# Pre-normalised two-layer graph attention network with MLP and residual

A Trainium2 kernel in Tile, and a series of changes to it. Each change is traced through the code, then its result is given.

The kernel normalises `x`, multiplies by `W1`, and for each of 49 node tiles stores feature rows in a DRAM `table`, attention terms in `state` and the self-loop contribution in `acc`. The sorted edges form 98 chunks of 1024; for each chunk `gather` fetches source rows by indirect DMA, `along` broadcasts destinations and source scores, `greatest` updates the running maxima of two node tiles on VectorE, and `add` rescales and accumulates through one-hot matmuls in PSUM. These four stages are staggered over loop iterations, and a `tc.For_i` pair handles any chunk that spans more than two node tiles. `aggregated` divides by the denominator and feeds the second layer, then the MLP and the residual sum. Tile orders the engines by each tile's readers and writers, and the rotating pool slots bound how far the stages run ahead.

## The reference

~~~python
import numpy as np
import jax
import jax.numpy as jnp
def _softmax(x, axis=-1):
    return jax.nn.softmax(x, axis=axis)
def _gelu(x):
    return jax.nn.gelu(x, approximate=True)
def _silu(x):
    return jax.nn.silu(x)
def _sigmoid(x):
    return jax.nn.sigmoid(x)
def _layernorm(x, axis=-1, eps=1e-05):
    m = jnp.mean(x, axis=axis, keepdims=True)
    v = jnp.var(x, axis=axis, keepdims=True)
    return (x - m) / jnp.sqrt(v + eps)
def _scatter_add(tgt, idx, src, axis=0):
    return tgt.at[idx].add(src)
def _segment_sum(src, seg, n):
    return jax.ops.segment_sum(src, seg, n)
kernel_name = 'mk_gnn_preln_d1_gnn_r8_1a2732'
def setup_inputs(seed: int=0):
    np.random.seed(seed)
    _w = jnp.asarray
    def _rec_inputs():
        import jax
        import jax.numpy as jnp
        _gk = jax.random.key(seed)
        x = -0.0001394 + 0.9999 * jax.random.normal(jax.random.fold_in(_gk, 1), (6250, 768), jnp.float32)
        src = jax.random.randint(jax.random.fold_in(_gk, 2), (100000,), 0, 6250, jnp.int32)
        dst = jax.random.randint(jax.random.fold_in(_gk, 3), (100000,), 0, 6250, jnp.int32)
        _o = jnp.argsort(dst, stable=True)
        src = src[_o]
        dst = dst[_o]
        return (x, src, dst)
    x, src, dst = _rec_inputs()
    def _L0_gnn_setup():
        import jax, jax.numpy as jnp
        import numpy as np
        N = 6250
        E = 200000
        IN_DIM = 768
        HID = 256
        OUT_DIM = 768
        HEADS = 4
        NEG_SLOPE = 0.2
        def gat_conv(x, src, dst, W, a_src, a_dst, bias, heads):
            n = x.shape[0]
            h = (x @ W).reshape(n, heads, -1)
            alpha_s = (h * a_src[None]).sum(-1)
            alpha_d = (h * a_dst[None]).sum(-1)
            e = jax.nn.leaky_relu(alpha_s[src] + alpha_d[dst], NEG_SLOPE)
            m = jax.ops.segment_max(e, dst, num_segments=n)
            e = jnp.exp(e - m[dst])
            denom = jax.ops.segment_sum(e, dst, num_segments=n)
            alpha = e / (denom[dst] + 1e-16)
            out = jax.ops.segment_sum(h[src] * alpha[:, :, None], dst, num_segments=n)
            return out.reshape(n, -1) + bias
        key = jax.random.key(seed)
        ks = jax.random.split(key, 12)
        C1 = HID // HEADS
        x = jax.random.normal(ks[0], (N, IN_DIM), dtype=jnp.float32)
        edge_index = jax.random.randint(ks[1], (2, E), 0, N, dtype=jnp.int64)
        sc = lambda f: 1.0 / np.sqrt(f)
        W1 = jax.random.normal(ks[2], (IN_DIM, HEADS * C1), jnp.float32) * sc(IN_DIM)
        a_src1 = jax.random.normal(ks[3], (HEADS, C1), jnp.float32) * sc(C1)
        a_dst1 = jax.random.normal(ks[4], (HEADS, C1), jnp.float32) * sc(C1)
        b1 = jnp.zeros((HEADS * C1,), jnp.float32)
        W2 = jax.random.normal(ks[5], (HID, HID), jnp.float32) * sc(HID)
        a_src2 = jax.random.normal(ks[6], (1, HID), jnp.float32) * sc(HID)
        a_dst2 = jax.random.normal(ks[7], (1, HID), jnp.float32) * sc(HID)
        b2 = jnp.zeros((HID,), jnp.float32)
        Wm1 = jax.random.normal(ks[8], (HID, HID), jnp.float32) * sc(HID)
        bm1 = jnp.zeros((HID,), jnp.float32)
        Wm2 = jax.random.normal(ks[9], (HID, OUT_DIM), jnp.float32) * sc(HID)
        bm2 = jnp.zeros((OUT_DIM,), jnp.float32)
        return {'x': x, 'edge_index': edge_index, 'W1': W1, 'a_src1': a_src1, 'a_dst1': a_dst1, 'b1': b1, 'W2': W2, 'a_src2': a_src2, 'a_dst2': a_dst2, 'b2': b2, 'Wm1': Wm1, 'bm1': bm1, 'Wm2': Wm2, 'bm2': bm2}
    _L0_gnn_all = _L0_gnn_setup()
    _L0_gnn_in = {k: v for k, v in _L0_gnn_all.items() if k in ('W1', 'a_src1', 'a_dst1', 'b1', 'W2', 'a_src2', 'a_dst2', 'b2', 'Wm1', 'bm1', 'Wm2', 'bm2')}
    del _L0_gnn_all
    return {'x': x, 'src': src, 'dst': dst, 'L0_gnn_W1': _L0_gnn_in['W1'], 'L0_gnn_a_src1': _L0_gnn_in['a_src1'], 'L0_gnn_a_dst1': _L0_gnn_in['a_dst1'], 'L0_gnn_b1': _L0_gnn_in['b1'], 'L0_gnn_W2': _L0_gnn_in['W2'], 'L0_gnn_a_src2': _L0_gnn_in['a_src2'], 'L0_gnn_a_dst2': _L0_gnn_in['a_dst2'], 'L0_gnn_b2': _L0_gnn_in['b2'], 'L0_gnn_Wm1': _L0_gnn_in['Wm1'], 'L0_gnn_bm1': _L0_gnn_in['bm1'], 'L0_gnn_Wm2': _L0_gnn_in['Wm2'], 'L0_gnn_bm2': _L0_gnn_in['bm2']}
def reference(x, src, dst, L0_gnn_W1, L0_gnn_a_src1, L0_gnn_a_dst1, L0_gnn_b1, L0_gnn_W2, L0_gnn_a_src2, L0_gnn_a_dst2, L0_gnn_b2, L0_gnn_Wm1, L0_gnn_bm1, L0_gnn_Wm2, L0_gnn_bm2):
    import jax
    import jax.numpy as jnp
    def _L0_gnn_ref(x, edge_index, W1, a_src1, a_dst1, b1, W2, a_src2, a_dst2, b2, Wm1, bm1, Wm2, bm2):
        import jax, jax.numpy as jnp
        import numpy as np
        N = 6250
        E = 200000
        IN_DIM = 768
        HID = 256
        OUT_DIM = 768
        HEADS = 4
        NEG_SLOPE = 0.2
        def gat_conv(x, src, dst, W, a_src, a_dst, bias, heads):
            n = x.shape[0]
            h = (x @ W).reshape(n, heads, -1)
            alpha_s = (h * a_src[None]).sum(-1)
            alpha_d = (h * a_dst[None]).sum(-1)
            e = jax.nn.leaky_relu(alpha_s[src] + alpha_d[dst], NEG_SLOPE)
            m = jax.ops.segment_max(e, dst, num_segments=n)
            e = jnp.exp(e - m[dst])
            denom = jax.ops.segment_sum(e, dst, num_segments=n)
            alpha = e / (denom[dst] + 1e-16)
            out = jax.ops.segment_sum(h[src] * alpha[:, :, None], dst, num_segments=n)
            return out.reshape(n, -1) + bias
        n = x.shape[0]
        loops = jnp.arange(n, dtype=edge_index.dtype)
        src = jnp.concatenate([edge_index[0], loops])
        dst = jnp.concatenate([edge_index[1], loops])
        h = gat_conv(x, src, dst, W1, a_src1, a_dst1, b1, HEADS)
        h = jax.nn.relu(h)
        h = gat_conv(h, src, dst, W2, a_src2, a_dst2, b2, 1)
        h = jax.nn.relu(h)
        h = jax.nn.relu(h @ Wm1 + bm1)
        return h @ Wm2 + bm2
    edge_index = jnp.stack([src, dst])
    h = jnp.maximum(_layernorm(x, axis=-1), 0.0)
    x = x + _L0_gnn_ref(h, edge_index, L0_gnn_W1, L0_gnn_a_src1, L0_gnn_a_dst1, L0_gnn_b1, L0_gnn_W2, L0_gnn_a_src2, L0_gnn_a_dst2, L0_gnn_b2, L0_gnn_Wm1, L0_gnn_bm1, L0_gnn_Wm2, L0_gnn_bm2)
    return x
~~~

## The kernel

This version passes the check below.

~~~python
from contextlib import ExitStack
import concourse.bass as bass
import concourse.tile as tile
from concourse import mybir
from concourse.bass import ds
from concourse.masks import make_identity
from concourse._compat import with_exitstack
F32 = mybir.dt.float32
BF16 = mybir.dt.bfloat16
I32 = mybir.dt.int32
AF = mybir.ActivationFunctionType
ALU = mybir.AluOpType
AX = mybir.AxisListType
ENG = mybir.EngineType
P = 128
N = 6250
E = 100000
IN_DIM = 768
HID = 256
OUT_DIM = 768
SLOPE = 0.2
EPS = 1e-5
BIG = 1e30
NT = -(-N // P)
NTP = NT + 1
TPC = 8
CH = P * TPC
NCH = -(-E // CH)
PAD_DST = 1 << 20
@with_exitstack
def kernel_body(
    ctx: ExitStack,
    tc: tile.TileContext,
    x: bass.AP,
    src_cols: bass.AP,
    dst_cols: bass.AP,
    dst_rows: bass.AP,
    W1: bass.AP,
    a_src1: bass.AP,
    a_dst1: bass.AP,
    b1: bass.AP,
    W2: bass.AP,
    a_src2: bass.AP,
    a_dst2: bass.AP,
    b2: bass.AP,
    Wm1: bass.AP,
    bm1: bass.AP,
    Wm2: bass.AP,
    bm2: bass.AP,
    out: bass.AP,
):
    nc = tc.nc
    KI = IN_DIM // P
    KH = HID // P
    def pool(name, bufs, **kw):
        return ctx.enter_context(tc.tile_pool(name=name, bufs=bufs, **kw))
    const = pool("const", 1)
    dram = pool("dram", 1, space=bass.MemoryType.DRAM)
    dram_as = pool("dram_as", 4, space=bass.MemoryType.DRAM)
    sm = pool("sm", 3)
    ps = pool("ps", 2, space=bass.MemoryType.PSUM)
    def bcast(src, n, off=0):
        return bass.AP(tensor=src.tensor, offset=src.offset + off, ap=[[0, P], [1, n]])
    ident = const.tile([P, P], F32, name="ident")
    make_identity(nc, ident)
    pidx = const.tile([P, 2], F32, name="pidx")
    nc.gpsimd.iota(pidx, pattern=[[P, 2]], base=0, channel_multiplier=1,
                   allow_small_or_imprecise_dtypes=True)
    iota2 = const.tile([P, 2 * P], F32, name="iota2")
    nc.gpsimd.iota(iota2, pattern=[[1, 2 * P]], base=0, channel_multiplier=0,
                   allow_small_or_imprecise_dtypes=True)
    first = const.tile([P, NTP], F32, name="first")
    nc.gpsimd.iota(first, pattern=[[P, NTP]], base=0, channel_multiplier=0,
                   allow_small_or_imprecise_dtypes=True)
    eps_c = const.tile([P, 1], F32, name="eps_c")
    nc.vector.memset(eps_c, EPS)
    att = {}
    for layer, s, d, b in ((1, a_src1, a_dst1, b1), (2, a_src2, a_dst2, b2)):
        for kind, v in (("s", s), ("d", d), ("b", b)):
            t = const.tile([P, HID], F32, name=f"att{layer}{kind}")
            nc.scalar.dma_start(t, bcast(v, HID))
            att[layer, kind] = t
    src_i = const.tile([P, NCH * TPC], I32, name="src_i")
    nc.scalar.dma_start(src_i, src_cols)
    dst_f = const.tile([P, NCH * TPC], F32, name="dst_f")
    once = ctx.enter_context(ExitStack())
    ones = once.enter_context(tc.tile_pool(name="once", bufs=1))
    dst_i = ones.tile([P, NCH * TPC], I32, name="dst_i")
    nc.scalar.dma_start(dst_i, dst_cols)
    nc.vector.tensor_copy(dst_f, dst_i)
    dri = ones.tile([NCH, CH], I32, name="dri")
    nc.scalar.dma_start(dri, dst_rows)
    drf = ones.tile([NCH, CH], F32, name="drf")
    nc.vector.tensor_copy(drf, dri)
    dstf_d = dram.tile([NCH, CH], F32, name="dstf_d")
    nc.scalar.dma_start(dstf_d, drf)
    ends = const.tile([P, 2], F32, name="ends")
    nc.vector.tensor_reduce(ends[:NCH, 0:1], drf, AX.X, ALU.min)
    real = ones.tile([NCH, CH], F32, name="real")
    nc.vector.tensor_scalar(real, drf, float(N - 1), None, ALU.min)
    nc.vector.tensor_reduce(ends[:NCH, 1:2], real, AX.X, ALU.max)
    ends_i = const.tile([P, 2], I32, name="ends_i")
    nc.vector.tensor_copy(ends_i[:NCH], ends[:NCH])
    ends_t = const.tile([P, 2], I32, name="ends_t")
    nc.vector.tensor_scalar(ends_t[:NCH], ends_i[:NCH], 7, None, ALU.arith_shift_right)
    lohi_d = dram.tile([NCH, 2], I32, name="lohi_d")
    nc.scalar.dma_start(lohi_d, ends_t[:NCH])
    lohi = const.tile([1, NCH, 2], I32, name="lohi")
    nc.scalar.dma_start(lohi, bass.AP(tensor=lohi_d.tensor, offset=lohi_d.offset,
                                      ap=[[0, 1], [2, NCH], [1, 2]]))
    span = const.tile([1, NCH], F32, name="span")
    nc.vector.tensor_sub(span, lohi[:, :, 1], lohi[:, :, 0])
    wide = const.tile([1, 1], F32, name="wide")
    nc.vector.tensor_reduce(wide, span, AX.X, ALU.max)
    more = const.tile([1, 1], I32, name="more")
    nc.vector.tensor_scalar(more, wide, 2.0, float(NCH), ALU.is_ge, ALU.mult)
    once.close()
    acc = const.tile([P, NTP, 4, HID // 4 + 1], F32, name="acc")
    nc.gpsimd.memset(acc[:, NT], 0.0)
    accf = acc.rearrange("p n h c -> p n (h c)")
    RW = 4 * (HID // 4 + 1)
    state = {}
    table = {}
    for layer, H in ((1, 4), (2, 1)):
        state[layer] = const.tile([P, NTP, 2, H], F32, name=f"state{layer}")
        nc.gpsimd.memset(state[layer][:, NT], 0.0)
        table[layer] = dram.tile([NT * P, HID + H], F32, name=f"table{layer}")
    def acc_view(H, sl):
        C = HID // H
        return accf[:, sl, :H * (C + 1)].rearrange("p n (h c) -> p n h c", h=H)
    def keep_nodes(wk, layer, H, i, h_ps):
        C = HID // H
        st = state[layer]
        row = wk.tile([P, HID + H], F32, name="row", tag="row")
        nc.scalar.activation(row[:, :HID], h_ps, AF.Copy)
        hv = h_ps.rearrange("p (h c) -> p h c", h=H)
        pr = wk.tile([P, 2, HID], F32, name="pr", tag="pr")
        nc.vector.tensor_mul(pr[:, 0], h_ps, att[layer, "s"])
        nc.vector.tensor_mul(pr[:, 1], h_ps, att[layer, "d"])
        nc.vector.tensor_reduce(st[:, i], pr.rearrange("p k (h c) -> p k h c", h=H), AX.X, ALU.add)
        nc.vector.tensor_copy(row[:, HID:], st[:, i, 0])
        av = acc_view(H, slice(i, i + 1))[:, 0]
        nc.scalar.activation(av[:, :, :C], hv, AF.Copy)
        nc.vector.memset(av[:, :, C:], 1.0)
        nc.sync.dma_start(table[layer][i * P:(i + 1) * P], row)
    def transposed(wk, t, k, name):
        o = wk.tile([P, k, P], F32, name=name, tag=name)
        for k0 in range(0, k, 4):
            n = min(4, k - k0)
            p = ps.tile([P, 4, P], F32, name="tp", tag="tp")
            for j in range(n):
                nc.tensor.transpose(p[:, j], t[:, (k0 + j) * P:(k0 + j + 1) * P], ident)
            nc.vector.tensor_copy(o[:, k0:k0 + n], p[:, :n])
        return o
    def load_x(xp, i):
        n = min(P, N - i * P)
        t = xp.tile([P, IN_DIM], F32, name="xt", tag="xt")
        if n < P:
            nc.vector.memset(t, 0.0)
        nc.sync.dma_start(t[:n], x[i * P:i * P + n])
        return t, n
    with tc.tile_pool(name="w1p", bufs=1) as wp, tc.tile_pool(name="x1", bufs=3) as xp, \
            tc.tile_pool(name="wk1", bufs=2) as wk:
        w1 = wp.tile([P, KI, HID], F32, name="w1")
        nc.sync.dma_start(w1, W1.rearrange("(k p) f -> p k f", p=P))
        for i in range(NT):
            xt, _ = load_x(xp, i)
            stats = sm.tile([P, 2, nc.vector.BN_STATS_DIM], F32, name="stats")
            for j in range(2):
                nc.vector.bn_stats(stats[:, j], xt[:, j * 384:(j + 1) * 384])
            mv = sm.tile([P, 2], F32, name="mv")
            nc.vector.bn_aggr(mv, stats)
            std = sm.tile([P, 1], F32, name="std")
            nc.scalar.activation(std, mv[:, 1:2], AF.Sqrt, bias=eps_c)
            rstd = sm.tile([P, 1], F32, name="rstd")
            nc.vector.reciprocal(rstd, std)
            shift = sm.tile([P, 1], F32, name="shift")
            nc.vector.tensor_scalar(shift, mv[:, 0:1], rstd, -1.0, ALU.mult, ALU.mult)
            xn = wk.tile([P, IN_DIM], F32, name="xn")
            nc.scalar.activation(xn, xt, AF.Relu, bias=shift, scale=rstd)
            xT = transposed(wk, xn, KI, "xT")
            h_ps = ps.tile([P, HID], F32, name="h_ps", tag="mm")
            for k in range(KI):
                nc.tensor.matmul(h_ps, xT[:, k], w1[:, k], start=(k == 0), stop=(k == KI - 1))
            keep_nodes(wk, 1, 4, i, h_ps)
    def gather(pools, layer, H, idx):
        gp, rows, eg = pools
        G = gp.tile([P, TPC, HID + H], F32, name="G", tag="G")
        for t in range(TPC):
            nc.gpsimd.indirect_dma_start(
                out=G[:, t], out_offset=None, in_=table[layer],
                in_offset=bass.IndirectOffsetOnAxis(ap=idx[:, t:t + 1], axis=0))
        s_ps = ps.tile([P, P], F32, name="s_ps", tag="tp")
        s_in = sm.tile([P, H, TPC], F32, name="s_in")
        nc.scalar.activation(s_in, G[:, :, HID:].rearrange("p t h -> p h t"), AF.Copy)
        nc.tensor.transpose(s_ps[:H * TPC], s_in.rearrange("p h t -> p (h t)"), ident)
        s_sb = sm.tile([H * TPC, P], F32, name="s_sb")
        nc.scalar.activation(s_sb, s_ps[:H * TPC], AF.Copy)
        s_d = dram_as.tile([H * TPC, P], F32, name="s_d", tag=f"s_d{layer}")
        nc.sync.dma_start(s_d, s_sb)
        return G, s_d
    def along(pools, H, s_d, drow_d):
        gp, rows, eg = pools
        drow = rows.tile([P, CH], F32, name="drow", tag="drow")
        nc.scalar.dma_start(drow, bcast(drow_d, CH))
        S = []
        for h in range(H):
            S.append(rows.tile([P, CH], F32, name="S", tag="S", bufs=5))
            nc.sync.dma_start(S[h], bcast(s_d, CH, h * CH))
        return drow, S
    def greatest(pools, layer, H, dcol, drow, S, b):
        gp, rows, eg = pools
        st = state[layer]
        base = sm.tile([P, 1], F32, name="base")
        nc.vector.tensor_copy(base, first[:, ds(b, 1)])
        nid = sm.tile([P, 2], F32, name="nid")
        nc.vector.tensor_scalar(nid, pidx, base, None, ALU.add)
        drel = sm.tile([P, TPC], F32, name="drel")
        nc.vector.tensor_scalar(drel, dcol, base, None, ALU.subtract)
        mask = eg.tile([P, 2, CH], F32, name="mask", tag="mask")
        pen = eg.tile([P, 2, CH], BF16, name="pen", tag="pen")
        for w in range(2):
            nc.vector.tensor_scalar(mask[:, w], drow, nid[:, w:w + 1], None, ALU.is_equal)
            nc.vector.tensor_scalar(pen[:, w], drow, nid[:, w:w + 1], -BIG, ALU.not_equal, ALU.mult)
        hot = eg.tile([P, TPC, 2 * P], F32, name="hot", tag="hot")
        for t in range(TPC):
            nc.vector.tensor_scalar(hot[:, t], iota2, drel[:, t:t + 1], None, ALU.is_equal)
        top = sm.tile([P, 2, H], F32, name="top")
        junk = eg.tile([P, CH], F32, name="junk", tag="junk", bufs=1)
        for h in range(H):
            for w in range(2):
                nc.vector.tensor_tensor_reduce(
                    out=junk, in0=pen[:, w], in1=S[h], scale=1.0, scalar=-BIG,
                    op0=ALU.add, op1=ALU.max, accum_out=top[:, w, h:h + 1])
        was = sm.tile([P, 2, 2, H], F32, name="was")
        nc.vector.tensor_copy(was, st[:, ds(b, 2)])
        new = sm.tile([P, 2, H], F32, name="new")
        nc.vector.tensor_max(new, was[:, :, 0], top)
        both = sm.tile([P, 2, 2, H], F32, name="both")
        nc.vector.tensor_add(both[:, :, 0], was[:, :, 0], was[:, :, 1])
        nc.vector.tensor_add(both[:, :, 1], new, was[:, :, 1])
        m = sm.tile([P, 2, 3, H], F32, name="m")
        bf = both.rearrange("p w k h -> p w (k h)")
        nc.vector.scalar_tensor_tensor(m[:, :, 0:2].rearrange("p w k h -> p w (k h)"),
                                       bf, SLOPE, bf, ALU.mult, ALU.max)
        nc.vector.tensor_copy(m[:, :, 2], was[:, :, 1])
        nc.vector.tensor_copy(st[:, ds(b, 2), 0], new)
        fall = sm.tile([P, 2, H], F32, name="fall")
        nc.vector.tensor_sub(fall, m[:, :, 0], m[:, :, 1])
        fade = sm.tile([P, 2, H], F32, name="fade")
        nc.scalar.activation(fade, fall, AF.Exp)
        return mask, hot, m, fade
    def add(pools, layer, H, G, mask, hot, m, fade, b):
        gp, rows, eg = pools
        C = HID // H
        e_ps = ps.tile([P, TPC, 2, H], F32, name="e_ps", tag="mm")
        for t in range(TPC):
            for w in range(2):
                nc.tensor.matmul(e_ps[:, t], mask[:, w, t * P:(t + 1) * P], m[:, w, 1:3],
                                 start=(w == 0), stop=(w == 1))
        z = sm.tile([P, TPC, H], F32, name="z")
        nc.vector.tensor_add(z, G[:, :, HID:], e_ps[:, :, 1])
        l = sm.tile([P, TPC, H], F32, name="l")
        nc.vector.scalar_tensor_tensor(l, z, SLOPE, z, ALU.mult, ALU.max)
        d = sm.tile([P, TPC, H], F32, name="d")
        nc.vector.tensor_sub(d, l, e_ps[:, :, 0])
        dn = sm.tile([P, TPC, H], F32, name="dn")
        nc.vector.tensor_scalar(dn, d, 0.0, None, ALU.min)
        wt = sm.tile([P, TPC, H], F32, name="wt")
        nc.scalar.activation(wt, dn, AF.Exp)
        hw = eg.tile([P, TPC, H, C + 1], F32, name="hw", tag="hw")
        if H == 1:
            for t in range(TPC):
                nc.scalar.activation(hw[:, t, 0, :C], G[:, t, :HID], AF.Copy, scale=wt[:, t])
        else:
            nc.vector.tensor_mul(hw[:, :, :, :C],
                                 G[:, :, :HID].rearrange("p t (h c) -> p t h c", h=H),
                                 wt.unsqueeze(3).to_broadcast([P, TPC, H, C]))
        nc.scalar.activation(hw[:, :, :, C], wt, AF.Copy)
        o_ps = ps.tile([P, 2, 512], F32, name="o_ps", tag="o")
        for w in range(2):
            for t in range(TPC):
                nc.tensor.matmul(o_ps[:, w, :H * (C + 1)], hot[:, t, w * P:(w + 1) * P],
                                 hw[:, t].rearrange("p h c -> p (h c)"),
                                 start=(t == 0), stop=(t == TPC - 1))
        kept = eg.tile([P, 2, RW], F32, name="kept", tag="kept")
        kv = kept[:, :, :H * (C + 1)].rearrange("p w (h c) -> p w h c", h=H)
        nc.vector.tensor_mul(kv, acc_view(H, ds(b, 2)),
                             fade.unsqueeze(3).to_broadcast([P, 2, H, C + 1]))
        nc.vector.tensor_add(accf[:, ds(b, 2), :H * (C + 1)], kept[:, :, :H * (C + 1)],
                             o_ps[:, :, :H * (C + 1)])
    def edges(layer, H):
        with tc.tile_pool(name=f"g{layer}", bufs=4) as gp, tc.tile_pool(name=f"rows{layer}", bufs=2) as rows, \
                tc.tile_pool(name=f"eg{layer}", bufs=2) as eg:
            edges_in((gp, rows, eg), layer, H)
    def edges_in(pools, layer, H):
        def first_tile(c):
            loads, (b,) = nc.values_load_multi_w_load_instructions(
                lohi[:, c, 0:1], engines=(ENG.DVE,), min_val=0, max_val=NT - 1, bass_reorder=False,
                skip_runtime_bounds_check_because="the node tiles were worked out from nodes' numbers")
            for ins in loads:
                tc.keep_in_program_order(ins)
            return b
        src_of = lambda c: src_i[:, c * TPC:(c + 1) * TPC]
        dst_of = lambda c: dst_f[:, c * TPC:(c + 1) * TPC]
        got, read, top, tiles = {}, {}, {}, {}
        for i in range(NCH + 3):
            a, r, g, d = i, i - 1, i - 2, i - 3
            if 0 <= g + 1 < NCH:
                tiles[g + 1] = first_tile(g + 1)
            if a < NCH:
                got[a] = gather(pools, layer, H, src_of(a))
            if 0 <= r < NCH:
                read[r] = along(pools, H, got[r][1], dstf_d[r:r + 1])
            if 0 <= g < NCH:
                top[g] = greatest(pools, layer, H, dst_of(g), *read.pop(g), tiles[g])
            if 0 <= d < NCH:
                add(pools, layer, H, got.pop(d)[0], *top.pop(d), tiles.pop(d))
        n_more = nc.values_load(more, min_val=0, max_val=NCH)
        with tc.For_i(0, n_more) as c:
            lo = nc.values_load(lohi[:, ds(c, 1), 0], min_val=0, max_val=NT - 1)
            hi = nc.values_load(lohi[:, ds(c, 1), 1], min_val=0, max_val=NT - 1)
            with tc.For_i(lo + 2, hi + 1, 2) as b_any:
                b = nc.s_assert_within(b_any, 2, NT - 1)
                idx = sm.tile([P, TPC], I32, name="idx")
                nc.sync.dma_start(idx, src_cols[:, ds(c * TPC, TPC)])
                di = sm.tile([P, TPC], I32, name="di")
                nc.sync.dma_start(di, dst_cols[:, ds(c * TPC, TPC)])
                df = sm.tile([P, TPC], F32, name="df")
                nc.vector.tensor_copy(df, di)
                G, s_d = gather(pools, layer, H, idx)
                drow, S = along(pools, H, s_d, dstf_d[ds(c, 1)])
                found = greatest(pools, layer, H, df, drow, S, b)
                add(pools, layer, H, G, *found, b)
    def aggregated(wk, layer, H, i):
        C = HID // H
        av = acc_view(H, slice(i, i + 1))[:, 0]
        den = sm.tile([P, H], F32, name="den", tag="den")
        nc.vector.tensor_scalar(den, av[:, :, C], 1e-16, None, ALU.add)
        rden = sm.tile([P, H], F32, name="rden", tag="rden")
        nc.vector.reciprocal(rden, den)
        o = wk.tile([P, HID], F32, name="o", tag="o")
        nc.vector.tensor_mul(o.rearrange("p (h c) -> p h c", h=H), av[:, :, :C],
                             rden.unsqueeze(2).to_broadcast([P, H, C]))
        ob = wk.tile([P, HID], F32, name="ob", tag="ob")
        nc.gpsimd.tensor_add(ob, o, att[layer, "b"])
        r = wk.tile([P, HID], F32, name="r", tag="r")
        nc.scalar.activation(r, ob, AF.Relu)
        return transposed(wk, r, KH, "rT")
    edges(1, 4)
    with tc.tile_pool(name="w2p", bufs=1) as wp, tc.tile_pool(name="wk2", bufs=3) as wk:
        w2 = wp.tile([P, KH, HID], F32, name="w2")
        nc.sync.dma_start(w2, W2.rearrange("(k p) f -> p k f", p=P))
        for i in range(NT):
            rT = aggregated(wk, 1, 4, i)
            h_ps = ps.tile([P, HID], F32, name="h_ps", tag="mm")
            for k in range(KH):
                nc.tensor.matmul(h_ps, rT[:, k], w2[:, k], start=(k == 0), stop=(k == KH - 1))
            keep_nodes(wk, 2, 1, i, h_ps)
    edges(2, 1)
    with tc.tile_pool(name="wmp", bufs=1) as wp, tc.tile_pool(name="x3", bufs=3) as xp, \
            tc.tile_pool(name="wk3", bufs=2) as wk:
        wm1 = wp.tile([P, KH, HID], F32, name="wm1")
        nc.scalar.dma_start(wm1, Wm1.rearrange("(k p) f -> p k f", p=P))
        wm2 = wp.tile([P, KH, OUT_DIM], F32, name="wm2")
        nc.scalar.dma_start(wm2, Wm2.rearrange("(k p) f -> p k f", p=P))
        bm1c = wp.tile([P, KH], F32, name="bm1c")
        with nc.allow_non_contiguous_dma(reason="256 numbers"):
            nc.scalar.dma_start(bm1c, bm1.rearrange("(k p) -> p k", p=P))
        bm2b = wp.tile([P, OUT_DIM], F32, name="bm2b")
        nc.scalar.dma_start(bm2b, bcast(bm2, OUT_DIM))
        for i in range(NT):
            xt, n = load_x(xp, i)
            xb = wk.tile([P, OUT_DIM], F32, name="xb")
            nc.gpsimd.tensor_add(xb, xt, bm2b)
            rT = aggregated(wk, 2, 1, i)
            m_ps = ps.tile([P, KH, P], F32, name="m_ps", tag="mm")
            for j in range(KH):
                for k in range(KH):
                    nc.tensor.matmul(m_ps[:, j], wm1[:, k, j * P:(j + 1) * P], rT[:, k],
                                     start=(k == 0), stop=(k == KH - 1))
            mT = wk.tile([P, KH, P], F32, name="mT")
            for j in range(KH):
                nc.scalar.activation(mT[:, j], m_ps[:, j], AF.Relu, bias=bm1c[:, j:j + 1])
            y_ps = ps.tile([P, 2, 512], F32, name="y_ps", tag="o")
            half = OUT_DIM // 2
            for s in range(2):
                for j in range(KH):
                    nc.tensor.matmul(y_ps[:, s, :half], mT[:, j], wm2[:, j, s * half:(s + 1) * half],
                                     start=(j == 0), stop=(j == KH - 1))
            y = wk.tile([P, 2, half], F32, name="y")
            nc.vector.tensor_add(y, xb.rearrange("p (s f) -> p s f", s=2), y_ps[:, :, :half])
            nc.sync.dma_start(out[i * P:i * P + n], y[:n].rearrange("p s f -> p (s f)"))
_WEIGHTS = ["W1", "a_src1", "a_dst1", "b1", "W2", "a_src2", "a_dst2", "b2", "Wm1", "bm1", "Wm2", "bm2"]
def kernel(**inputs):
    import numpy as np
    import concourse.bacc as bacc
    from concourse.bass_utils import run_bass_kernel_spmd
    pad = NCH * CH - E
    src = np.pad(np.asarray(inputs["src"]), (0, pad))
    dst = np.pad(np.asarray(inputs["dst"]), (0, pad), constant_values=PAD_DST)
    arrays = {
        "x": np.ascontiguousarray(inputs["x"]),
        "src_cols": np.ascontiguousarray(src.reshape(-1, P).T),
        "dst_cols": np.ascontiguousarray(dst.reshape(-1, P).T),
        "dst_rows": dst.reshape(NCH, CH),
    }
    for name in _WEIGHTS:
        arrays[name] = np.ascontiguousarray(inputs[f"L0_gnn_{name}"])
    arrays = {f"in_{name}": a for name, a in arrays.items()}
    nc = bacc.Bacc("TRN2", target_bir_lowering=False, num_devices=1)
    args = [nc.dram_tensor(name, a.shape, mybir.dt.from_np(a.dtype), kind="ExternalInput").ap()
            for name, a in arrays.items()]
    args.append(nc.dram_tensor("out_0", (N, OUT_DIM), F32, kind="ExternalOutput").ap())
    with tile.TileContext(nc) as tc:
        kernel_body(tc, *args)
    r = run_bass_kernel_spmd(nc, [arrays], core_ids=[0])
    return r.results[0]["out_0"]
~~~

## The check

Each version is built for the chip and then run in the instruction-level simulator with its race detector on. The run must end, and the outputs must be finite and agree with the reference within bounds. A version can fail by a data race (a PSUM bank conflict among them), a semaphore race, a deadlock, NaN or inf, wrong values, a read of memory that it has not written, or a refusal by the build. The simulator fills memory that was never written with NaN and refuses most reads of bytes that still belong to an earlier tile. Tile gives a tile its slot at its first write; tiles of one tag take their slots in the order in which the code first writes them, while other ready work may be reordered; a deadlock over slots is found when the kernel is built.

## Change 1, to the kernel above

~~~diff
--- before.py
+++ after.py
@@ -183,8 +183,10 @@
             for k in range(KI):
                 nc.tensor.matmul(h_ps, xT[:, k], w1[:, k], start=(k == 0), stop=(k == KI - 1))
             keep_nodes(wk, 1, 4, i, h_ps)
-    def gather(pools, layer, H, idx):
+    def chunk(pools, layer, H, idx, dcol, drow, b):
         gp, rows, eg = pools
+        C = HID // H
+        st = state[layer]
         G = gp.tile([P, TPC, HID + H], F32, name="G", tag="G")
         for t in range(TPC):
             nc.gpsimd.indirect_dma_start(
@@ -207,10 +209,6 @@
         for h in range(H):
             S.append(rows.tile([P, CH], F32, name="S", tag="S", bufs=5))
             nc.sync.dma_start(S[h], bcast(s_d, CH, h * CH))
-        return drow, S
-    def greatest(pools, layer, H, dcol, drow, S, b):
-        gp, rows, eg = pools
-        st = state[layer]
         base = sm.tile([P, 1], F32, name="base")
         nc.vector.tensor_copy(base, first[:, ds(b, 1)])
         nid = sm.tile([P, 2], F32, name="nid")
@@ -249,10 +247,6 @@
         nc.vector.tensor_sub(fall, m[:, :, 0], m[:, :, 1])
         fade = sm.tile([P, 2, H], F32, name="fade")
         nc.scalar.activation(fade, fall, AF.Exp)
-        return mask, hot, m, fade
-    def add(pools, layer, H, G, mask, hot, m, fade, b):
-        gp, rows, eg = pools
-        C = HID // H
         e_ps = ps.tile([P, TPC, 2, H], F32, name="e_ps", tag="mm")
         for t in range(TPC):
             for w in range(2):
@@ -294,6 +288,7 @@
                 tc.tile_pool(name=f"eg{layer}", bufs=2) as eg:
             edges_in((gp, rows, eg), layer, H)
     def edges_in(pools, layer, H):
+        rows = pools[1]
         def first_tile(c):
             loads, (b,) = nc.values_load_multi_w_load_instructions(
                 lohi[:, c, 0:1], engines=(ENG.DVE,), min_val=0, max_val=NT - 1, bass_reorder=False,
@@ -301,37 +296,29 @@
             for ins in loads:
                 tc.keep_in_program_order(ins)
             return b
-        src_of = lambda c: src_i[:, c * TPC:(c + 1) * TPC]
-        dst_of = lambda c: dst_f[:, c * TPC:(c + 1) * TPC]
-        got, read, top, tiles = {}, {}, {}, {}
-        for i in range(NCH + 3):
-            a, r, g, d = i, i - 1, i - 2, i - 3
-            if 0 <= g + 1 < NCH:
-                tiles[g + 1] = first_tile(g + 1)
-            if a < NCH:
-                got[a] = gather(pools, layer, H, src_of(a))
-            if 0 <= r < NCH:
-                read[r] = along(pools, H, got[r][1], dstf_d[r:r + 1])
-            if 0 <= g < NCH:
-                top[g] = greatest(pools, layer, H, dst_of(g), *read.pop(g), tiles[g])
-            if 0 <= d < NCH:
-                add(pools, layer, H, got.pop(d)[0], *top.pop(d), tiles.pop(d))
+        after = first_tile(0)
+        for c in range(NCH):
+            b = after
+            if c + 1 < NCH:
+                after = first_tile(c + 1)
+            drow = rows.tile([P, CH], F32, name="drow", tag="drow")
+            nc.scalar.dma_start(drow, bcast(dstf_d, CH, c * CH))
+            chunk(pools, layer, H, src_i[:, c * TPC:(c + 1) * TPC], dst_f[:, c * TPC:(c + 1) * TPC], drow, b)
         n_more = nc.values_load(more, min_val=0, max_val=NCH)
         with tc.For_i(0, n_more) as c:
             lo = nc.values_load(lohi[:, ds(c, 1), 0], min_val=0, max_val=NT - 1)
             hi = nc.values_load(lohi[:, ds(c, 1), 1], min_val=0, max_val=NT - 1)
             with tc.For_i(lo + 2, hi + 1, 2) as b_any:
                 b = nc.s_assert_within(b_any, 2, NT - 1)
+                drow = rows.tile([P, CH], F32, name="drow", tag="drow")
+                nc.scalar.dma_start(drow, bcast(dstf_d[ds(c, 1)], CH))
                 idx = sm.tile([P, TPC], I32, name="idx")
                 nc.sync.dma_start(idx, src_cols[:, ds(c * TPC, TPC)])
                 di = sm.tile([P, TPC], I32, name="di")
                 nc.sync.dma_start(di, dst_cols[:, ds(c * TPC, TPC)])
                 df = sm.tile([P, TPC], F32, name="df")
                 nc.vector.tensor_copy(df, di)
-                G, s_d = gather(pools, layer, H, idx)
-                drow, S = along(pools, H, s_d, dstf_d[ds(c, 1)])
-                found = greatest(pools, layer, H, df, drow, S, b)
-                add(pools, layer, H, G, *found, b)
+                chunk(pools, layer, H, idx, df, drow, b)
     def aggregated(wk, layer, H, i):
         C = HID // H
         av = acc_view(H, slice(i, i + 1))[:, 0]
~~~

The change replaces the header of `gather` with that of `chunk`, removes the headers of `greatest` and `add`, and replaces the staggered loop with one `drow` load and one `chunk` call per chunk. Two things are to be checked: whether every call of `chunk` runs through to the update of `accf`, and whether each `drow` is read by the mask and penalty comparisons of its own chunk.

In the edited file the body of `chunk` runs from `gp, rows, eg = pools` to `nc.sync.dma_start(s_d, s_sb)`. The next line is `return G, s_d`, which the diff keeps, and after it stands `def along(pools, H, s_d, drow_d):` at the same depth as `chunk`. The `S` loads, the maxima, the matmuls and the closing `nc.vector.tensor_add(accf[:, ds(b, 2), :H * (C + 1)], ...)` therefore belong to `along`. Both call sites of `along` are removed by the diff. Each call of `chunk` ends after writing `s_d`, and its return value is dropped.

`nc.scalar.dma_start(drow, bcast(dstf_d, CH, c * CH))` fills each `drow` of the unrolled loop, but the comparisons into `mask` and `pen` sit in `along`, so the parameter `drow` of `chunk` is never read.

`accf` keeps what `keep_nodes` put there: `h` and a denominator of 1.0. `aggregated` thus works on each node's own features alone. The 100000 edges, 16 per node on average, contribute nothing in either layer, so the output is finite but wrong.

Verdict: it gives wrong values.

Result: the version gave wrong values.

~~~text
output 0 (6250, 768): relative error 1.653e-01 (under 2e-2 is asked for); farthest at (2441, 201): -1.0042288303375244 for -0.008041903376579285
~~~

## Change 2, to the kernel above

~~~diff
--- before.py
+++ after.py
@@ -183,8 +183,10 @@
             for k in range(KI):
                 nc.tensor.matmul(h_ps, xT[:, k], w1[:, k], start=(k == 0), stop=(k == KI - 1))
             keep_nodes(wk, 1, 4, i, h_ps)
-    def gather(pools, layer, H, idx):
+    def chunk(pools, layer, H, idx, dcol, drow, b):
         gp, rows, eg = pools
+        C = HID // H
+        st = state[layer]
         G = gp.tile([P, TPC, HID + H], F32, name="G", tag="G")
         for t in range(TPC):
             nc.gpsimd.indirect_dma_start(
@@ -198,19 +200,10 @@
         nc.scalar.activation(s_sb, s_ps[:H * TPC], AF.Copy)
         s_d = dram_as.tile([H * TPC, P], F32, name="s_d", tag=f"s_d{layer}")
         nc.sync.dma_start(s_d, s_sb)
-        return G, s_d
-    def along(pools, H, s_d, drow_d):
-        gp, rows, eg = pools
-        drow = rows.tile([P, CH], F32, name="drow", tag="drow")
-        nc.scalar.dma_start(drow, bcast(drow_d, CH))
         S = []
         for h in range(H):
             S.append(rows.tile([P, CH], F32, name="S", tag="S", bufs=5))
             nc.sync.dma_start(S[h], bcast(s_d, CH, h * CH))
-        return drow, S
-    def greatest(pools, layer, H, dcol, drow, S, b):
-        gp, rows, eg = pools
-        st = state[layer]
         base = sm.tile([P, 1], F32, name="base")
         nc.vector.tensor_copy(base, first[:, ds(b, 1)])
         nid = sm.tile([P, 2], F32, name="nid")
@@ -249,10 +242,6 @@
         nc.vector.tensor_sub(fall, m[:, :, 0], m[:, :, 1])
         fade = sm.tile([P, 2, H], F32, name="fade")
         nc.scalar.activation(fade, fall, AF.Exp)
-        return mask, hot, m, fade
-    def add(pools, layer, H, G, mask, hot, m, fade, b):
-        gp, rows, eg = pools
-        C = HID // H
         e_ps = ps.tile([P, TPC, 2, H], F32, name="e_ps", tag="mm")
         for t in range(TPC):
             for w in range(2):
@@ -294,6 +283,7 @@
                 tc.tile_pool(name=f"eg{layer}", bufs=2) as eg:
             edges_in((gp, rows, eg), layer, H)
     def edges_in(pools, layer, H):
+        rows = pools[1]
         def first_tile(c):
             loads, (b,) = nc.values_load_multi_w_load_instructions(
                 lohi[:, c, 0:1], engines=(ENG.DVE,), min_val=0, max_val=NT - 1, bass_reorder=False,
@@ -301,37 +291,29 @@
             for ins in loads:
                 tc.keep_in_program_order(ins)
             return b
-        src_of = lambda c: src_i[:, c * TPC:(c + 1) * TPC]
-        dst_of = lambda c: dst_f[:, c * TPC:(c + 1) * TPC]
-        got, read, top, tiles = {}, {}, {}, {}
-        for i in range(NCH + 3):
-            a, r, g, d = i, i - 1, i - 2, i - 3
-            if 0 <= g + 1 < NCH:
-                tiles[g + 1] = first_tile(g + 1)
-            if a < NCH:
-                got[a] = gather(pools, layer, H, src_of(a))
-            if 0 <= r < NCH:
-                read[r] = along(pools, H, got[r][1], dstf_d[r:r + 1])
-            if 0 <= g < NCH:
-                top[g] = greatest(pools, layer, H, dst_of(g), *read.pop(g), tiles[g])
-            if 0 <= d < NCH:
-                add(pools, layer, H, got.pop(d)[0], *top.pop(d), tiles.pop(d))
+        after = first_tile(0)
+        for c in range(NCH):
+            b = after
+            if c + 1 < NCH:
+                after = first_tile(c + 1)
+            drow = rows.tile([P, CH], F32, name="drow", tag="drow")
+            nc.scalar.dma_start(drow, bcast(dstf_d, CH, c * CH))
+            chunk(pools, layer, H, src_i[:, c * TPC:(c + 1) * TPC], dst_f[:, c * TPC:(c + 1) * TPC], drow, b)
         n_more = nc.values_load(more, min_val=0, max_val=NCH)
         with tc.For_i(0, n_more) as c:
             lo = nc.values_load(lohi[:, ds(c, 1), 0], min_val=0, max_val=NT - 1)
             hi = nc.values_load(lohi[:, ds(c, 1), 1], min_val=0, max_val=NT - 1)
             with tc.For_i(lo + 2, hi + 1, 2) as b_any:
                 b = nc.s_assert_within(b_any, 2, NT - 1)
+                drow = rows.tile([P, CH], F32, name="drow", tag="drow")
+                nc.scalar.dma_start(drow, bcast(dstf_d[ds(c, 1)], CH))
                 idx = sm.tile([P, TPC], I32, name="idx")
                 nc.sync.dma_start(idx, src_cols[:, ds(c * TPC, TPC)])
                 di = sm.tile([P, TPC], I32, name="di")
                 nc.sync.dma_start(di, dst_cols[:, ds(c * TPC, TPC)])
                 df = sm.tile([P, TPC], F32, name="df")
                 nc.vector.tensor_copy(df, di)
-                G, s_d = gather(pools, layer, H, idx)
-                drow, S = along(pools, H, s_d, dstf_d[ds(c, 1)])
-                found = greatest(pools, layer, H, df, drow, S, b)
-                add(pools, layer, H, G, *found, b)
+                chunk(pools, layer, H, idx, df, drow, b)
     def aggregated(wk, layer, H, i):
         C = HID // H
         av = acc_view(H, slice(i, i + 1))[:, 0]
~~~

The change merges `gather`, `along`, `greatest` and `add` into `chunk`, and replaces the staggered loop with one `drow` load and one `chunk` call per chunk. Two things are to be checked: whether `b` keeps its chunk's tile until its last use although `first_tile(c + 1)` is issued earlier, and whether `bcast(dstf_d, CH, c * CH)` reads exactly the row of chunk `c`.

`b = after` binds the value of chunk `c` before `after = first_tile(c + 1)` binds the name to the value of a second load, so two tile numbers are live during a chunk. The loads go to `engines=(ENG.DVE,)` and pass through `tc.keep_in_program_order(ins)`. Every use of `b` in `chunk` is on that engine: `first[:, ds(b, 1)]`, `st[:, ds(b, 2)]`, `st[:, ds(b, 2), 0]`, `acc_view(H, ds(b, 2))` and `accf[:, ds(b, 2), ...]`, all in `nc.vector` instructions. Chunk `c` addresses its own tile to the end.

`dstf_d` is `[NCH, CH]`, 98 rows of 1024 contiguous elements. `bcast` starts at `src.offset + off`, here `c * 1024`, with `[[0, P], [1, n]]`: 1024 consecutive elements repeated on 128 partitions. That is row `c`, and row 97 ends at element 100352, the tensor's end.

The merged body carries one chunk from `G` to `accf`. `S` takes 4 of its 5 slots per chunk in layer 1, freed by that chunk's own reductions, and `drow` takes one of 2.

Verdict: it passes the check.

Result: the version passed the check.

## Change 3, on top of change 2

~~~diff
--- before.py
+++ after.py
@@ -200,10 +200,8 @@
         nc.scalar.activation(s_sb, s_ps[:H * TPC], AF.Copy)
         s_d = dram_as.tile([H * TPC, P], F32, name="s_d", tag=f"s_d{layer}")
         nc.sync.dma_start(s_d, s_sb)
-        S = []
-        for h in range(H):
-            S.append(rows.tile([P, CH], F32, name="S", tag="S", bufs=5))
-            nc.sync.dma_start(S[h], bcast(s_d, CH, h * CH))
+        S = rows.tile([P, H, CH], F32, name="S", tag="S")
+        nc.sync.dma_start(S.rearrange("p h e -> p (h e)"), bcast(s_d, H * CH))
         base = sm.tile([P, 1], F32, name="base")
         nc.vector.tensor_copy(base, first[:, ds(b, 1)])
         nid = sm.tile([P, 2], F32, name="nid")
@@ -211,7 +209,7 @@
         drel = sm.tile([P, TPC], F32, name="drel")
         nc.vector.tensor_scalar(drel, dcol, base, None, ALU.subtract)
         mask = eg.tile([P, 2, CH], F32, name="mask", tag="mask")
-        pen = eg.tile([P, 2, CH], BF16, name="pen", tag="pen")
+        pen = eg.tile([P, 2, CH], F32, name="pen", tag="pen")
         for w in range(2):
             nc.vector.tensor_scalar(mask[:, w], drow, nid[:, w:w + 1], None, ALU.is_equal)
             nc.vector.tensor_scalar(pen[:, w], drow, nid[:, w:w + 1], -BIG, ALU.not_equal, ALU.mult)
@@ -219,11 +217,11 @@
         for t in range(TPC):
             nc.vector.tensor_scalar(hot[:, t], iota2, drel[:, t:t + 1], None, ALU.is_equal)
         top = sm.tile([P, 2, H], F32, name="top")
-        junk = eg.tile([P, CH], F32, name="junk", tag="junk", bufs=1)
-        for h in range(H):
-            for w in range(2):
+        junk = eg.tile([P, CH], F32, name="junk", tag="junk")
+        for w in range(2):
+            for h in range(H):
                 nc.vector.tensor_tensor_reduce(
-                    out=junk, in0=pen[:, w], in1=S[h], scale=1.0, scalar=-BIG,
+                    out=junk, in0=pen[:, w], in1=S[:, h], scale=1.0, scalar=-BIG,
                     op0=ALU.add, op1=ALU.max, accum_out=top[:, w, h:h + 1])
         was = sm.tile([P, 2, 2, H], F32, name="was")
         nc.vector.tensor_copy(was, st[:, ds(b, 2)])
~~~

The change loads all heads of `S` into one tile by one DMA, makes `pen` F32, gives `junk` the pool's two buffers, and swaps the order of the reduction loops. Two things are to be checked: whether `S[:, h]` receives the `s_d` values of head `h` in edge order, and whether the resized `S`, `pen` and `junk` fit in SBUF beside the other open pools.

The transpose of `s_in` puts head `h` and column `t` in row `h * 8 + t` of `s_d`, so element `h * 1024 + t * 128 + p` is edge `t * 128 + p` of head `h`. `bcast(s_d, H * CH)` reads those 4096 elements in order, and `S.rearrange("p h e -> p (h e)")` stores them in the same order. `S[:, h]` holds head `h` in edge order.

In layer 1, `S` is 16384 bytes in two slots, and with `drow` the `rows` pool takes 40960 bytes per partition. `G` takes four slots of 8320, or 33280. From `const`, still open, `acc` takes 52000, the six `att` tiles 6144, and `src_i` and `dst_f` 6272. The Trainium skill's page on SBUF gives about 208 KiB usable per partition, 212992 bytes, so at most 74336 remain, before `sm` and the smaller constants are counted.

The `eg` pool holds two slots per tag: `mask`, `pen` and `hot` 16384 each, `junk` 8192, `hw` 16640, `kept` 4160. That is 78144 bytes, so the pool cannot be placed and the build refuses it.

Verdict: the build refuses it.

Result: the version was refused by the build.

~~~text
ValueError: Not enough space for pool "eg1" with 76.3125 kb per partition, max_allocated=0 in MemoryType.SB. There was 61.25 kb per partition left
  Pool allocated at kernel.py:281
  line 396, in kernel: kernel_body(tc, *args)
~~~
